# A change to a kernel

A Trainium2 kernel in Tile for eight cores. Each change is traced through the code before it is run; then its result is given, and at the end why.

## The inputs

From the reference program:

~~~python
kernel_name = 'mk_adj_preln_d4_adj_r2_5a9217'
~~~

The reference program's inputs, by name, type and shape, before any split over the cores:

~~~text
x: bfloat16 [2048, 128]
adj: bfloat16 [2048, 2048]
L0_gnn_weight: bfloat16 [128, 128]
L0_gnn_att_weight: bfloat16 [4, 64]
L2_gnn_W: bfloat16 [3, 128, 128]
L3_gnn_W: bfloat16 [128, 128]
L3_gnn_a: bfloat16 [1, 256]
~~~

## The kernel

This version passes the check below. Lines that stand in the diff are not repeated here, as marked.

~~~python
from concourse import mybir
import concourse.bass as bass
from concourse.masks import make_identity
BF = mybir.dt.bfloat16
F32 = mybir.dt.float32
OP = mybir.AluOpType
ACTF = mybir.ActivationFunctionType
AX = mybir.AxisListType
# ... lines 9 to 18 stand in the diff
    nc = tc.nc
    x, adj = ins["x"], ins["adj"]
    out = outs[0]
    PE, DVE, ACT = mybir.EngineType.PE, mybir.EngineType.DVE, mybir.EngineType.Activation
    with tc.sbuf_pool(name="sb", bufs=1) as sb, tc.sbuf_pool(name="wk", bufs=2) as wk, \
            tc.psum_pool(name="ps", bufs=1) as ps, tc.manual_schedule(engines={PE, DVE, ACT}):
        def psbig():
            return ps.tile([128, 2, 512], F32, name="pbig", tag="big", bufs=2)
        def psmm(shape, dt=F32):
            return ps.tile(shape, dt, name="pmm", tag="mm", bufs=2)
        def behind(ld, trig):
            tc.add_manual_dep(ld.ins, trig.ins.name, mybir.DependencyInfo(mybir.DependencyClass.Sync, mybir.DependencyReason.DATA),
# ... lines 31 to 41 stand in the diff
        arv = adj[bass.ds(pid * 256, 256), :].rearrange("(p t) j -> p t j", t=2)
# ... lines 43 to 53 stand in the diff
        ident = sb.tile([128, 128], BF, name="ident")
# ... lines 55 to 81 stand in the diff
                (recv,) = cc.sems
# ... lines 83 to 101 stand in the diff
        nc.gpsimd.tensor_tensor(out=tmp[:], in0=wext[:, 0:128].rearrange("p (h o) -> p h o", h=4).unsqueeze(1).to_broadcast([128, 2, 4, 32]),
                                in1=attb[:].rearrange("p h s o -> p s h o"), op=OP.mult)
        st = wk.tile([128, 2, 6], F32, name="st")
        mv = wk.tile([128, 2, 2], F32, name="mv")
        ls = wk.tile([128, 2], F32, name="ls")
        rs = wk.tile([128, 2], F32, name="rs")
        xc = wk.tile([128, 2, 128], F32, name="xc")
        for t in range(2):
            nc.vector.bn_stats(out=st[:, t], in_=xb[:, t])
        for t in range(2):
            nc.vector.bn_aggr(out=mv[:, t], in_=st[:, t])
        nc.scalar.activation(ls[:], mv[:, :, 1], ACTF.Ln, bias=epst[:, 0:1])
# ... lines 114 to 193 stand in the diff
            pbs[R] = psbig()
            for t in range(2):
                nc.tensor.matmul(pbs[R][:, t], mrow[:, t, R * 256 + 1:(R + 1) * 256:2], diag[:, t].rearrange("p h i -> p (h i)"),
                                 start=True, stop=True, skip_group_check=True)
        def relu(R):
            ea = wk.tile([128, 4, 2, 128], BF, name="ea", bufs=3)
            eas[R] = ea
            for h in range(4):
                src = pbs[R][:, :, h * 128:(h + 1) * 128]
                if h == 3 and R in DHELP:
                    nc.vector.tensor_scalar(out=ea[:, h], in0=src, scalar1=gn[:, R, h:h + 1], scalar2=0.0, op0=OP.add, op1=OP.max)
# ... lines 205 to 227 stand in the diff
                             start=first[t], stop=False, skip_group_check=True)
            first[t] = False
        def attC(R, t, last=False):
            for h in range(4):
# ... lines 232 to 297 stand in the diff
        acol = sb.tile([128, 8, 2, 256], BF, name="acol")
        acv = adj[:, bass.ds(pid * 256, 256)].rearrange("(r p t) i -> p r t i", r=8, t=2)
        for r in range(8):
            behind(nc.sync.dma_start(out=acol[:, r], in_=acv[:, r]), trigb)
        w2 = sb.tile([128, 3, 128], BF, name="w2")
        behind(nc.sync.dma_start(out=w2[:], in_=ins["L2_gnn_W"][:, :, :].rearrange("k o c -> o k c")), trigb)
        w3 = sb.tile([128, 128], BF, name="w3")
        behind(nc.sync.dma_start(out=w3[:], in_=ins["L3_gnn_W"][:, :]), trigb)
        a3 = sb.tile([128, 2, 128], BF, name="a3")
        behind(nc.sync.dma_start(out=a3[:].rearrange("p s o -> p (s o)"), in_=ins["L3_gnn_a"][:, :].to_broadcast([128, 256])), trigb)
        x1 = sb.tile([128, 2, 128], F32, name="x1")
# ... lines 309 to 399 stand in the diff
        for t in range(2):
# ... lines 401 to 450 stand in the diff
                                 start=(c == 0 and j % 2 == 0), stop=(c == 15), skip_group_check=True)
        pY = ps.tile([128, 2, 128], F32, name="pY", tag="acc1")
        a3ts = {}
        def finish(R, pn, js):
            lo, n = js[0] * 256, len(js) * 256
            sl = slice(lo, lo + n)
            if R not in a3ts:
                a3ts[R] = wk.tile([128, 512], BF, name="a3t")
            sq = wk.tile([128, 512], F32, name="sq")
            nc.scalar.activation(sq[:, sl], pn, ACTF.Square)
            nc.scalar.activation(sq[:, sl], sq[:, sl], ACTF.Ln, bias=epst[:, 1:2])
            rc = wk.tile([128, 512], BF, name="rc")
            nc.scalar.activation(rc[:, sl], sq[:, sl], ACTF.Exp, scale=-1.0)
            dT = wk.tile([128, 2, 256], BF, name="dT")
            for tj in js:
                nc.vector.tensor_scalar(out=dT[:, tj], in0=qr3[:], scalar1=sc(R, 2, tj), scalar2=1.0, op0=OP.mult, op1=OP.max)
            dn = wk.tile([128, 512], BF, name="dn")
            nc.vector.tensor_tensor(out=dn[:, sl], in0=pn, in1=dT[:].rearrange("p a b -> p (a b)")[:, sl], op=OP.mult)
            nc.vector.tensor_tensor(out=a3ts[R][:, sl], in0=dn[:, sl], in1=rc[:, sl], op=OP.mult)
        def ymm(R, js):
            for tj in js:
                for t in range(2):
                    nc.tensor.matmul(pY[:, t], a3ts[R][:, tj * 256 + t * 128:tj * 256 + (t + 1) * 128],
                                     evx[:, R, tj * 128:(tj + 1) * 128],
                                     start=(R == 0 and tj == 0 and t == 0), stop=(R == 7 and tj == 1), skip_group_check=True)
        pns = {}
        for R in range(4, 8):
            pn = psmm([128, 2, 256])
            pns[R] = pn
            for tj in range(2):
                for c in range(16):
                    nc.tensor.matmul(pn[:, tj], den3[c][:, R, tj * 128:(tj + 1) * 128], at[:, c // 2, c % 2],
                                     start=(c == 0 and tj == 0), stop=(c == 15), skip_group_check=True)
                if R == 4 and tj == 0:
                    finish(0, g1[0][:, 0], (0, 1))
                if R == 4 and tj == 1:
                    finish(1, g1[0][:, 1], (0, 1))
                    ymm(0, (0, 1))
                if R == 5 and tj == 0:
                    finish(2, g1[1][:, 0], (0, 1))
                    ymm(1, (0, 1))
                if R == 5 and tj == 1:
                    finish(3, g1[1][:, 1], (0, 1))
                    ymm(2, (0, 1))
                if R == 6 and tj == 0:
                    finish(4, pns[4][:].rearrange("p a b -> p (a b)"), (0, 1))
                    ymm(3, (0, 1))
                if R == 6 and tj == 1:
                    finish(5, pns[5][:].rearrange("p a b -> p (a b)"), (0, 1))
                    ymm(4, (0, 1))
                if R == 7 and tj == 0:
                    finish(6, pns[6][:].rearrange("p a b -> p (a b)"), (0, 1))
                    finish(7, pn[:, 0], (0,))
                    ymm(5, (0, 1))
        ymm(6, (0, 1))
        finish(7, pn[:, 1], (1,))
        ymm(7, (0,))
# ... lines 508 to 527 stand in the diff
~~~

## The check

Each version is built for the chip and then run in the instruction-level simulator with its race detector on. The run must end, and the outputs must be finite and agree with the reference within bounds. A version can fail by a data race, a semaphore race, a deadlock, NaN or inf, wrong values, a read of memory that it has not written, or a refusal by the build. The simulator fills memory that was never written with NaN and refuses most reads of bytes that still belong to an earlier tile. Tile gives a tile its slot at its first write; tiles of one tag take their slots in the order in which the code first writes them, while other ready work may be reordered; a deadlock over slots is found when the kernel is built. The race detector takes semaphore waits and drains, with what follows from them, as order. Queue order serves between TensorE's matmuls and transposes, except in the row-tile case below; on another engine it does not order a compute instruction's write after an earlier compute instruction's read, whatever the distance. It also counts as data races, when nothing orders them, two engines on one PSUM bank and 32-partition quadrant, reads included; two matmuls from different row tiles of one tiling mode into one bank and quadrant; and two Pool instructions in which different Q7 cores both read or both write the same 16 partitions, the cores being counted from each operand's start partition. A wait on an engine's compute instruction covers its earlier compute instructions. Most reads of SBUF or PSUM bytes last written under another tensor's name are refused, padding included.

## Change 1, to the kernel above

~~~diff
--- before.py
+++ after.py
@@ -9,10 +9,11 @@
 GROUPS = [list(range(8))]
 H = 4
 EPS = 1e-5
-NW0, NW1, NW2A, NW2, NW3, NW4A, NW4, NW5A, NW5 = 6, 3, 3, 6, 9, 3, 6, 3, 8
-DHELP = (1, 3, 5, 7)
+NWS, NW3, NW4, NW5A, NW5 = 8, 4, 6, 3, 5
+DHELP = (1, 5, 7)
 POOLR = (0, 2, 4, 6)
 LIM = 40.0
+TINY = 1e-30
 def input_shard_spec():
     return {"x": (("core_a", "core_b", "hbm"), None)}
 def kernel(tc, ins, outs):
@@ -31,11 +32,11 @@
                               reason="load behind the send")
         xb = sb.tile([128, 2, 128], BF, name="xb")
         nc.sync.dma_start(out=xb[:], in_=x[:, :].rearrange("(p t) f -> p t f", t=2))
+        attb = sb.tile([128, 4, 2, 32], BF, name="attb")
+        nc.sync.dma_start(out=attb[:].rearrange("p h s o -> p (h s o)"),
+                          in_=ins["L0_gnn_att_weight"][:, :].rearrange("(u h) o -> u (h o)", u=1).to_broadcast([128, 256]))
         wext = sb.tile([128, 136], BF, name="wext")
         nc.scalar.dma_start(out=wext[:, 0:128], in_=ins["L0_gnn_weight"][:, :])
-        attb = sb.tile([128, 4, 2, 32], BF, name="attb")
-        nc.scalar.dma_start(out=attb[:].rearrange("p h s o -> p (h s o)"),
-                            in_=ins["L0_gnn_att_weight"][:, :].rearrange("(u h) o -> u (h o)", u=1).to_broadcast([128, 256]))
         nc.scalar.preload_act_table_set("natural_log_exp_and_others")
         pid = nc.sync.partition_id()
         arow = sb.tile([128, 2, 2048], BF, name="arow")
@@ -43,11 +44,16 @@
         for q in range(2):
             for t in range(2):
                 nc.sync.dma_start(out=arow[:, t, q * 1024:(q + 1) * 1024], in_=arv[:, t, q * 1024:(q + 1) * 1024])
+        wz = sb.tile([128, 512], BF, name="wz")
+        nc.vector.memset(wz[:], 0.0)
         epst = sb.tile([128, 2], F32, name="epst")
         nc.vector.memset(epst[:, 0:1], EPS)
         nc.vector.memset(epst[:, 1:2], 1e-30)
         ones = sb.tile([128, 128], BF, name="ones")
         nc.vector.memset(ones[:], 1.0)
+        tinyb = sb.tile([128, 4, 33], BF, name="tinyb")
+        nc.vector.memset(tinyb[:], 0.0)
+        nc.vector.memset(tinyb[:, :, 32], TINY / 128)
         evbf = sb.tile([128, 8 * 396 + 64], BF, name="evb")
         nc.vector.memset(evbf[:, 8 * 396:], 0.0)
         evb = evbf[:, 0:8 * 396].rearrange("p (r f) -> p r f", r=8)
@@ -55,27 +61,34 @@
         make_identity(nc, ident[:])
         identf = sb.tile([128, 128], F32, name="identf")
         make_identity(nc, identf[:])
-        def ln_a(src, t, st, mv):
-            nc.vector.bn_stats(out=st[:, t], in_=src[:, t])
-            nc.vector.bn_aggr(out=mv[:, t], in_=st[:, t])
-        def ln_tiles(src, dst, ts):
+        def after(a, b):
+            tc.add_manual_dep(a.ins, b.ins.name, mybir.DependencyInfo(mybir.DependencyClass.NoSync, mybir.DependencyReason.SCHED_ONLY),
+                              reason="queue order")
+        def ln2(pre, src, dst):
             st = wk.tile([128, 2, 6], F32, name="st")
             mv = wk.tile([128, 2, 2], F32, name="mv")
             ls = wk.tile([128, 2], F32, name="ls")
             rs = wk.tile([128, 2], F32, name="rs")
             xc = wk.tile([128, 2, 128], F32, name="xc")
-            lo, hi = ts[0], ts[-1] + 1
-            for t in ts:
-                nc.vector.bn_stats(out=st[:, t], in_=src[:, t])
-            for t in ts:
-                nc.vector.bn_aggr(out=mv[:, t], in_=st[:, t])
-            nc.scalar.activation(ls[:, lo:hi], mv[:, lo:hi, 1], ACTF.Ln, bias=epst[:, 0:1])
-            nc.scalar.activation(rs[:, lo:hi], ls[:, lo:hi], ACTF.Exp, scale=-0.5)
-            for t in ts:
-                nc.vector.tensor_scalar(out=xc[:, t], in0=src[:, t], scalar1=mv[:, t, 0:1], scalar2=0.0,
-                                        op0=OP.subtract, op1=OP.max)
-            for t in ts:
+            def sub(t):
+                nc.vector.tensor_scalar(out=xc[:, t], in0=src[:, t], scalar1=mv[:, t, 0:1], scalar2=0.0, op0=OP.subtract, op1=OP.max)
+            def scale(t):
                 nc.vector.tensor_scalar_mul(dst[:, t], xc[:, t], rs[:, t:t + 1])
+            def rstd(t):
+                nc.scalar.activation(ls[:, t:t + 1], mv[:, t, 1:2], ACTF.Ln, bias=epst[:, 0:1])
+                nc.scalar.activation(rs[:, t:t + 1], ls[:, t:t + 1], ACTF.Exp, scale=-0.5)
+            pre(0)
+            nc.vector.bn_stats(out=st[:, 0], in_=src[:, 0])
+            nc.vector.bn_aggr(out=mv[:, 0], in_=st[:, 0])
+            rstd(0)
+            sub(0)
+            pre(1)
+            nc.vector.bn_stats(out=st[:, 1], in_=src[:, 1])
+            scale(0)
+            nc.vector.bn_aggr(out=mv[:, 1], in_=st[:, 1])
+            rstd(1)
+            sub(1)
+            scale(1)
         def allgather(every, mine):
             m = mine if len(mine.shape) == 2 else mine.rearrange("p a b -> p (a b)")
             with tc.collective(replica_groups=GROUPS, shared_outs=[every], sems=1) as cc:
@@ -83,19 +96,19 @@
                 inc = cc.remote_dma_broadcast_einops(every, m, remote_sem=recv, repeat="R p f -> S p R f")
                 cc.wait_inc(recv, inc, acquire=[every])
                 return cc.last_trigger
-        def transpose2(src, dst):
-            pt = psmm([128, 2, 128], BF)
-            for t in range(2):
-                nc.tensor.transpose(pt[:, t], src[:, t], ident[:])
-            nc.vector.tensor_copy(dst[:], pt[:])
+        def allgather2(every, mine):
+            with tc.collective(replica_groups=GROUPS, shared_outs=every, sems=2) as cc:
+                incs = [cc.remote_dma_broadcast_einops(e, m, remote_sem=s, repeat="R p f -> S p R f")
+                        for e, m, s in zip(every, mine, cc.sems)]
+                for e, s, inc in zip(every, cc.sems, incs):
+                    cc.wait_inc(s, inc, acquire=[e])
+                return cc.last_trigger
         def warm(n, src=None):
             pw_ = psbig()
             for _ in range(n):
-                nc.tensor.matmul(pw_[:, 0], ident[:], at[:, 0].rearrange("p a b -> p (a b)") if src is None else src, start=True, stop=True,
-                                 skip_group_check=True)
-        def after(a, b):
-            tc.add_manual_dep(a.ins, b.ins.name, mybir.DependencyInfo(mybir.DependencyClass.NoSync, mybir.DependencyReason.SCHED_ONLY),
-                              reason="queue order")
+                nc.tensor.matmul(pw_[:, 0], ident[:] if src is None else ones[:], at[:, 0].rearrange("p a b -> p (a b)") if src is None else src,
+                                 start=True, stop=True, skip_group_check=True)
+        warm(NWS, wz[:])
         h0 = sb.tile([128, 2, 128], BF, name="h0")
         wa = sb.tile([128, 2, 4], F32, name="wa")
         tmp = wk.tile([128, 2, 4, 32], F32, name="watmp", bufs=1)
@@ -114,80 +127,89 @@
         nc.scalar.activation(rs[:], ls[:], ACTF.Exp, scale=-0.5)
         for t in range(2):
             nc.vector.tensor_scalar(out=xc[:, t], in0=xb[:, t], scalar1=mv[:, t, 0:1], scalar2=0.0, op0=OP.subtract, op1=OP.max)
+        for t in range(2):
+            nc.vector.tensor_scalar_mul(h0[:, t], xc[:, t], rs[:, t:t + 1])
         nc.vector.tensor_reduce(out=wa[:], in_=tmp[:], axis=AX.X, op=OP.add)
-        for t in range(2):
-            nc.vector.tensor_scalar_mul(h0[:, t], xc[:, t], rs[:, t:t + 1])
         nc.vector.tensor_copy(wext[:, 128:136], wa[:].rearrange("p s h -> p (s h)"))
         mrow = sb.tile([128, 2, 2048], BF, name="mrow")
-        mdeg = sb.tile([128, 2, 2], F32, name="mdeg")
         def mask_rows(q, t):
             nc.vector.tensor_scalar(out=mrow[:, t, q * 1024:(q + 1) * 1024], in0=arow[:, t, q * 1024:(q + 1) * 1024],
-                                    scalar1=0.0, scalar2=0.0, op0=OP.is_gt, op1=OP.add, accum_out=mdeg[:, t, q:q + 1])
+                                    scalar1=0.0, scalar2=None, op0=OP.is_gt)
+        mt = sb.tile([128, 8, 2, 256], BF, name="mt")
+        colps = {}
+        def cols_t(srct, q):
+            pt = psmm([128, 2, 2, 256], BF)
+            colps[q] = pt
+            for rr in range(2):
+                for tj in range(2):
+                    for t in range(2):
+                        nc.tensor.transpose(pt[:, rr, tj, t * 128:(t + 1) * 128],
+                                            srct[:, t, (2 * q + rr) * 256 + tj:(2 * q + rr + 1) * 256:2], ident[:])
+        def cols_e(dst, q, act):
+            if act:
+                nc.scalar.copy(dst[:, 2 * q:2 * q + 2], colps[q][:])
+            else:
+                nc.vector.tensor_copy(dst[:, 2 * q:2 * q + 2], colps[q][:])
         paya = sb.tile([128, 18], F32, name="paya")
+        pcl = paya[:, 2:18].rearrange("p (t h) -> p t h", t=2)
         h0T = sb.tile([128, 2, 128], BF, name="h0T")
         pt0 = psmm([128, 2, 128], BF)
         for t in range(2):
             nc.tensor.transpose(pt0[:, t], h0[:, t], ident[:])
-        nc.scalar.activation(h0T[:], pt0[:], ACTF.Copy, accum_out=paya[:, 9:10])
-        pwh = psmm([128, 2, 136])
+        nc.scalar.activation(h0T[:], pt0[:], ACTF.Copy, accum_out=paya[:, 0:1])
+        pwh = ps.tile([128, 2, 136], F32, name="pwh", tag="acc1")
         for t in range(2):
             nc.tensor.matmul(pwh[:, t], h0T[:, t], wext[:], start=(t == 0), stop=(t == 1), skip_group_check=True)
         mask_rows(0, 0)
-        pcl = sb.tile([128, 2, 8], F32, name="pcl")
-        nc.vector.tensor_scalar(out=pcl[:], in0=pwh[:, :, 128:136], scalar1=LIM, scalar2=-LIM, op0=OP.min, op1=OP.max)
-        nc.vector.tensor_copy(paya[:, 10:18].rearrange("p (t h) -> p t h", t=2), pcl[:, :, 4:8])
-        nc.vector.tensor_copy(paya[:, 0:8].rearrange("p (t h) -> p t h", t=2), pwh[:, :, 132:136])
-        nc.vector.tensor_reduce(out=paya[:, 8:9], in_=pwh[:, :, 128:136], axis=AX.XY, op=OP.max, apply_absolute_value=True)
+        nc.vector.tensor_scalar(out=pcl, in0=pwh[:, :, 128:136], scalar1=LIM, scalar2=-LIM, op0=OP.min, op1=OP.max)
+        nc.vector.tensor_reduce(out=paya[:, 1:2], in_=pwh[:, :, 128:136], axis=AX.XY, op=OP.max, apply_absolute_value=True)
         eva = sb.tile([128, 8, 18], F32, name="eva")
-        allgather(eva[:], paya[:])
         payb = sb.tile([128, 396], BF, name="payb")
         payD = payb[:, 0:264].rearrange("p (t h o) -> p t h o", t=2, h=4)
         payC = payb[:, 264:396].rearrange("p (h o) -> p h o", h=4)
         ec = sb.tile([128, 3, 4], F32, name="ec")
         rf = sb.tile([128, 2, 4], F32, name="rf")
-        nc.scalar.activation(ec[:, 0:2], pcl[:, :, 4:8], ACTF.Exp, scale=0.2)
-        nc.scalar.activation(ec[:, 2], pcl[:, 1, 4:8], ACTF.Exp)
-        nc.scalar.activation(rf[:], pcl[:, :, 0:4], ACTF.Exp, scale=0.8)
-        nc.scalar.copy(payD[:, :, :, 32], ec[:, 0:2])
-        nc.scalar.copy(payC[:, :, 32], ec[:, 2])
-        whv = pwh[:, :, 0:128].rearrange("p t (h o) -> p t h o", h=4)
+        diag = sb.tile([128, 2, 4, 128], BF, name="diag")
+        with tc.collective(replica_groups=GROUPS, shared_outs=[eva[:], evb], sems=2) as cc:
+            ra, rb = cc.sems
+            ia = cc.remote_dma_broadcast_einops(eva[:], paya[:], remote_sem=ra, repeat="R p f -> S p R f")
+            nc.scalar.activation(ec[:, 0:2], pcl[:, :, 4:8], ACTF.Exp, scale=0.2)
+            nc.scalar.activation(ec[:, 2], pcl[:, 1, 4:8], ACTF.Exp)
+            nc.scalar.activation(rf[:], pcl[:, :, 0:4], ACTF.Exp, scale=0.8)
+            nc.scalar.copy(payD[:, :, :, 32], ec[:, 0:2])
+            nc.scalar.copy(payC[:, :, 32], ec[:, 2])
+            whv = pwh[:, :, 0:128].rearrange("p t (h o) -> p t h o", h=4)
+            nc.vector.tensor_tensor(out=payD[:, :, :, 0:32], in0=whv, in1=ec[:, 0:2].unsqueeze(3).to_broadcast([128, 2, 4, 32]), op=OP.mult)
+            nc.vector.tensor_tensor(out=payC[:, :, 0:32], in0=whv[:, 1], in1=ec[:, 2].unsqueeze(2).to_broadcast([128, 4, 32]), op=OP.mult)
+            for h in range(4):
+                nc.vector.tensor_scalar_mul(diag[:, 0, h], ident[:], rf[:, 0, h:h + 1])
+            ib = cc.remote_dma_broadcast_einops(evb, payb[:], remote_sem=rb, repeat="R p f -> S p R f")
+            trigb = cc.last_trigger
+            dgi = nc.gpsimd.affine_select(out=diag[:, 1], in_=rf[:, 1].unsqueeze(2).to_broadcast([128, 4, 128]), compare_op=OP.is_equal,
+                                          fill=0.0, base=0, pattern=[[0, 4], [-1, 128]], channel_multiplier=1)
+            after(dgi, trigb)
+            cc.wait_inc(ra, ia, acquire=[eva[:]])
+            cc.wait_inc(rb, ib, acquire=[evb])
+        mask_rows(0, 1)
+        cols_t(mrow, 0)
+        cols_e(mt, 0, False)
+        payw = sb.tile([128, 136], F32, name="payw")
+        nc.scalar.copy(payw[:, 0:128].bitcast(BF).rearrange("p (t f) -> p t f", t=2), pwh[:, :, 0:128])
+        nc.scalar.copy(payw[:, 128:136].rearrange("p (t h) -> p t h", t=2), pwh[:, :, 132:136])
         praw = sb.tile([128, 2, 4], F32, name="praw")
-        nc.vector.tensor_copy(praw[:], pwh[:, :, 128:132])
-        nc.vector.tensor_tensor(out=payD[:, :, :, 0:32], in0=whv, in1=ec[:, 0:2].unsqueeze(3).to_broadcast([128, 2, 4, 32]), op=OP.mult)
-        nc.vector.tensor_tensor(out=payC[:, :, 0:32], in0=whv[:, 1], in1=ec[:, 2].unsqueeze(2).to_broadcast([128, 4, 32]), op=OP.mult)
-        trigb = allgather(evb, payb[:])
-        payw = sb.tile([128, 2, 128], BF, name="payw")
-        nc.scalar.copy(payw[:], pwh[:, :, 0:128])
-        diag = sb.tile([128, 2, 4, 128], BF, name="diag")
+        nc.scalar.copy(praw[:], pwh[:, :, 128:132])
         rrow = sb.tile([128, 4, 256], BF, name="rrow")
-        for t in range(2):
-            for h in range(4):
-                if t == 0:
-                    nc.vector.tensor_scalar_mul(diag[:, t, h], ident[:], rf[:, t, h:h + 1])
-                else:
-                    nc.scalar.mul(diag[:, t, h], ident[:], rf[:, t, h:h + 1])
-        mask_rows(0, 1)
-        for t in range(2):
-            prr = ps.tile([128, 4, 128], F32, name="prr", tag=f"acc{t}")
-            nc.tensor.matmul(prr[:].rearrange("p h i -> p (h i)"), ones[:], diag[:, t].rearrange("p h i -> p (h i)"), start=True, stop=True)
-            nc.scalar.copy(rrow[:, :, t * 128:(t + 1) * 128], prr[:])
-        mt = sb.tile([128, 8, 2, 256], BF, name="mt")
-        def mask_cols(q, act):
-            pt = psmm([128, 2, 2, 256], BF)
-            for rr in range(2):
-                for tj in range(2):
-                    for t in range(2):
-                        nc.tensor.transpose(pt[:, rr, tj, t * 128:(t + 1) * 128],
-                                            mrow[:, t, (2 * q + rr) * 256 + tj:(2 * q + rr + 1) * 256:2], ident[:])
-            if act:
-                nc.scalar.copy(mt[:, 2 * q:2 * q + 2], pt[:])
-            else:
-                nc.vector.tensor_copy(mt[:, 2 * q:2 * q + 2], pt[:])
+        prr = psbig()
+        for t in range(2):
+            nc.tensor.matmul(prr[:, t], ones[:], diag[:, t].rearrange("p h i -> p (h i)"), start=True, stop=True, skip_group_check=True)
+            nc.scalar.copy(rrow[:, :, t * 128:(t + 1) * 128], prr[:, t].rearrange("p (h i) -> p h i", h=4))
         gg = sb.tile([128, 8, 4], F32, name="gg")
         gn = sb.tile([128, 8, 4], F32, name="gn")
-        nc.scalar.activation(gg[:], eva[:, :, 10:14], ACTF.Exp, scale=0.8)
         nc.scalar.activation(gn[:], eva[:, :, 14:18], ACTF.Exp, scale=-0.8)
+        nc.scalar.activation(gg[:], eva[:, :, 6:10], ACTF.Exp, scale=0.8)
+        mask_rows(1, 0)
         nc.vector.tensor_scalar(out=gn[:], in0=gn[:], scalar1=-1.0, scalar2=None, op0=OP.mult)
+        mask_rows(1, 1)
         pat = [ps.tile([128, 4, 96], F32, name=f"pat{t}", tag=f"acc{t}") for t in range(2)]
         pbs, ems, eas, emi = {}, {}, {}, {}
         def dg(R):
@@ -205,23 +227,22 @@
                 else:
                     nc.scalar.activation(ea[:, h], src, ACTF.Relu, bias=gn[:, R, h:h + 1])
         def vmask(R):
-            ev = wk.tile([128, 4, 256], BF, name="ev", bufs=3)
+            ev = wk.tile([128, 4, 256], BF, name="ev", bufs=4)
             for h in range(4):
                 nc.vector.tensor_scalar(out=ev[:, h], in0=rrow[:, h], scalar1=gg[:, R, h:h + 1], scalar2=1.0,
                                         op0=OP.mult, op1=OP.max)
-            em = wk.tile([128, 4, 256], BF, name="em", bufs=3)
+            em = wk.tile([128, 4, 256], BF, name="em", bufs=4)
             ems[R] = em
             eng = nc.gpsimd if R in POOLR else nc.vector
             emi[R] = eng.tensor_tensor(out=em[:], in0=ev[:], in1=mt[:, R, 0].unsqueeze(1).to_broadcast([128, 4, 256]), op=OP.mult)
             if R in POOLR:
                 after(emi[R], trigb)
         first = [True, True]
-        def attD(R, t, last=False):
+        def attD(R, t):
             sl = slice(t * 128, (t + 1) * 128)
             for h in range(4):
                 nc.tensor.matmul(pat[t][:, h], ems[R][:, h, sl], evb[:, R, h * 33:h * 33 + 96],
-                                 start=first[t] and h == 0, stop=last and h == 3, skip_group_check=True)
-            first[t] = False
+                                 start=False, stop=False, skip_group_check=True)
         def mpay(R, t):
             sl = slice(t * 128, (t + 1) * 128)
             nc.tensor.matmul(pat[t][:, :, 0:33], mt[:, R, 1, sl], evb[:, R, 132:264].rearrange("p (h o) -> p h o", h=4),
@@ -232,66 +253,49 @@
                 o = R * 396 + 264 + h * 33
                 nc.tensor.matmul(pat[t][:, h], eas[R][:, h, t], evbf[:, o:o + 96],
                                  start=False, stop=last and h == 3, skip_group_check=True)
-        def ordD(R):
-            for t in range(2):
-                attD(R, t)
-        def ordC(R):
-            for t in range(2):
-                mpay(R, t)
-                attC(R, t)
-        mask_cols(0, False)
+        hs = sb.tile([128, 1], F32, name="hs")
+        hsr = sb.tile([128, 128], BF, name="hsr")
+        flg = sb.tile([128, 1], F32, name="flg")
+        evw = sb.tile([128, 8, 136], F32, name="evw")
+        VO = [0, 2, 1, 4, 3, 6, 5, 7]
+        AO = {0: (), 1: (1,), 2: (0,), 3: (3, 2), 4: (), 5: (5, 4), 6: (6,), 7: (7,)}
         dg(0)
         dg(1)
+        cols_t(mrow, 1)
         vmask(0)
-        mask_rows(1, 0)
-        vmask(1)
-        mask_rows(1, 1)
-        mask_cols(1, False)
+        cols_e(mt, 1, False)
         vmask(2)
-        emp = sb.tile([128, 2], F32, name="emp")
-        hs = sb.tile([128, 1], F32, name="hs")
-        hsr = sb.tile([128, 128], BF, name="hsr")
-        meanb = sb.tile([128, 4, 33], BF, name="meanb")
-        dge = sb.tile([128, 2, 128], BF, name="dge")
-        flg = sb.tile([128, 1], F32, name="flg")
-        evw = sb.tile([128, 8, 256], BF, name="evw")
-        DPOS = {0: (), 1: (1,), 2: (0,), 3: (3,), 4: (2,), 5: (5,), 6: (4,), 7: (7, 6)}
         for R in range(8):
             relu(R)
-            if R + 3 < 8 and R != 0:
-                vmask(R + 2)
-            elif R in (5, ):
-                vmask(R + 2)
-            if R in (0, 2):
-                mask_cols(2 + R // 2, False)
-            for r in DPOS[R]:
-                if R < 7:
-                    ordD(r)
+            if R == 0:
+                vmask(VO[2])
+            if R in (0, 1):
+                cols_t(mrow, 2 + R)
+                cols_e(mt, 2 + R, R == 1)
+            if R + 3 < 8:
+                vmask(VO[R + 3])
             if R < 7:
-                ordC(R)
-            if R + 2 < 8:
-                dg(R + 2)
-            if R == 2:
-                nc.vector.tensor_tensor(out=emp[:], in0=mdeg[:, :, 0], in1=mdeg[:, :, 1], op=OP.add)
-                nc.vector.tensor_scalar(out=emp[:], in0=emp[:], scalar1=0.0, scalar2=None, op0=OP.is_equal)
-                nc.vector.tensor_reduce(out=hs[:], in_=eva[:, :, 9], axis=AX.X, op=OP.add)
-                nc.vector.tensor_scalar(out=hsr[:], in0=hs[:].to_broadcast([128, 128]), scalar1=1.0 / 2048.0, scalar2=None, op0=OP.mult)
                 for t in range(2):
-                    nc.vector.tensor_scalar_mul(dge[:, t], ident[:], emp[:, t:t + 1])
-                nc.vector.memset(meanb[:, :, 32], 1.0)
-                nc.vector.tensor_reduce(out=flg[:], in_=eva[:, :, 8], axis=AX.X, op=OP.max)
-                pmean = psmm([128, 128])
-                nc.tensor.matmul(pmean[:], hsr[:], wext[:, 0:128], start=True, stop=True)
-                nc.vector.tensor_copy(meanb[:, :, 0:32], pmean[:].rearrange("p (h o) -> p h o", h=4))
-            if R == 4:
+                    mpay(R, t)
+                    attC(R, t)
+                if R + 2 < 8:
+                    dg(R + 2)
+                for r in AO[R]:
+                    for t in range(2):
+                        attD(r, t)
+            if R == 3:
+                nc.vector.tensor_reduce(out=hs[:], in_=eva[:, :, 0], axis=AX.X, op=OP.add)
+                nc.vector.tensor_scalar(out=hsr[:], in0=hs[:].to_broadcast([128, 128]), scalar1=TINY / 2048.0, scalar2=None, op0=OP.mult)
                 for t in range(2):
-                    nc.tensor.matmul(pat[t][:, :, 0:33], dge[:, t], meanb[:], start=False, stop=False, skip_group_check=True)
-        for t in range(2):
-            for r in DPOS[7]:
+                    nc.tensor.matmul(pat[t][:, :, 0:33], ones[:], tinyb[:], start=False, stop=False, skip_group_check=True)
+                    nc.tensor.matmul(pat[t][:, :, 0:32], hsr[:], wext[:, 0:128].rearrange("p (h o) -> p h o", h=4),
+                                     start=False, stop=False, skip_group_check=True)
+                nc.vector.tensor_reduce(out=flg[:], in_=eva[:, :, 1], axis=AX.X, op=OP.max)
+        for t in range(2):
+            for r in AO[7]:
                 attD(r, t)
             mpay(7, t)
             attC(7, t, True)
-        warm(NW0, mrow[:, 0, 0:512])
         trigw = allgather(evw[:], payw[:])
         after(trigw, emi[2])
         after(emi[4], trigw)
@@ -309,91 +313,91 @@
         h1 = sb.tile([128, 2, 128], BF, name="h1")
         den = sb.tile([128, 2, 4], F32, name="den")
         att = sb.tile([128, 2, 4, 32], F32, name="att")
-        for t in range(2):
+        def attdiv(t):
             nc.vector.reciprocal(den[:, t], pat[t][:, :, 32])
             nc.vector.tensor_tensor(out=att[:, t], in0=pat[t][:, :, 0:32], in1=den[:, t].unsqueeze(2).to_broadcast([128, 4, 32]), op=OP.mult)
-        for t in range(2):
+        def res0(t):
+            attdiv(t)
             nc.vector.tensor_add(x1[:, t], xb[:, t], att[:, t].rearrange("p h o -> p (h o)"))
-            ln_tiles(x1, h1, (t,))
+        ln2(res0, x1, h1)
+        ev1 = [sb.tile([128, 8, 128], BF, name=f"ev1{t}") for t in range(2)]
+        allgather2([e[:] for e in ev1], [h1[:, t] for t in range(2)])
         at = sb.tile([128, 8, 2, 256], BF, name="at")
-        def adj_cols(q, act):
-            pt = psmm([128, 2, 2, 256], BF)
-            for rr in range(2):
-                for tj in range(2):
-                    for t in range(2):
-                        nc.tensor.transpose(pt[:, rr, tj, t * 128:(t + 1) * 128],
-                                            arow[:, t, (2 * q + rr) * 256 + tj:(2 * q + rr + 1) * 256:2], ident[:])
-            if act:
-                nc.scalar.copy(at[:, 2 * q:2 * q + 2], pt[:])
-            else:
-                nc.vector.tensor_copy(at[:, 2 * q:2 * q + 2], pt[:])
-        ev1 = sb.tile([128, 8, 256], BF, name="ev1")
-        allgather(ev1[:], h1[:])
-        adj_cols(0, True)
-        adj_cols(1, False)
-        pdeg = psmm([128, 2, 96])
+        pdeg = ps.tile([128, 2, 96], F32, name="pdeg", tag="acc0")
         for t in range(2):
             for c in range(16):
                 nc.tensor.matmul(pdeg[:, t], acol[:, c // 2, c % 2, t::2], ones[:, 0:96],
                                  start=(t == 0 and c == 0), stop=(c == 15), skip_group_check=True)
         idg = sb.tile([128, 2], F32, name="idg")
         dz = sb.tile([128, 2], F32, name="dz")
+        cols_t(arow, 0)
+        cols_e(at, 0, True)
         nc.vector.tensor_scalar(out=dz[:], in0=pdeg[:, :, 0], scalar1=0.0, scalar2=None, op0=OP.is_equal)
         nc.vector.tensor_add(idg[:], pdeg[:, :, 0], dz[:])
         nc.vector.reciprocal(idg[:], idg[:])
         nc.vector.tensor_scalar(out=dz[:], in0=dz[:], scalar1=-1.0, scalar2=1.0, op0=OP.mult, op1=OP.add)
         nc.vector.tensor_mul(idg[:], idg[:], dz[:])
+        cols_t(arow, 1)
+        cols_e(at, 1, False)
         w2T = sb.tile([128, 3, 128], BF, name="w2T")
-        pw = psmm([128, 3, 128], BF)
+        pw = ps.tile([128, 3, 128], BF, name="pw", tag="acc1")
         for k in range(3):
             nc.tensor.transpose(pw[:, k], w2[:, k], ident[:])
         w2f = sb.tile([128, 3, 128], F32, name="w2f")
+        x2 = sb.tile([128, 2, 128], F32, name="x2")
+        h2 = sb.tile([128, 2, 128], BF, name="h2")
+        p1 = [psmm([128, 128]) for t in range(2)]
+        for tj in range(2):
+            for t in range(2):
+                for r in range(8):
+                    nc.tensor.matmul(p1[t][:], acol[:, r, tj, t::2], ev1[tj][:, r],
+                                     start=(tj == 0 and r == 0), stop=(tj == 1 and r == 7))
+        def res1(t):
+            nc.vector.scalar_tensor_tensor(out=x2[:, t], in0=p1[t][:], scalar=idg[:, t:t + 1], in1=x1[:, t],
+                                           op0=OP.mult, op1=OP.add)
+        ln2(res1, x2, h2)
+        ev2 = [sb.tile([128, 8, 128], BF, name=f"ev2{t}") for t in range(2)]
+        allgather2([e[:] for e in ev2], [h2[:, t] for t in range(2)])
+        cols_t(arow, 2)
+        cols_e(at, 2, True)
+        cols_t(arow, 3)
+        cols_e(at, 3, False)
+        h2T = sb.tile([128, 2, 128], BF, name="h2T")
+        pt2 = psmm([128, 2, 128], BF)
+        for t in range(2):
+            nc.tensor.transpose(pt2[:, t], h2[:, t], ident[:])
+        nc.scalar.copy(h2T[:], pt2[:])
         nc.vector.tensor_copy(w2f[:], pw[:])
-        nc.vector.tensor_sub(w2T[:, 0], w2f[:, 0], w2f[:, 2])
         nc.vector.tensor_copy(w2T[:, 1], w2f[:, 1])
         nc.vector.tensor_scalar_mul(w2T[:, 2], w2f[:, 2], 2.0)
-        warm(NW1)
-        x2 = sb.tile([128, 2, 128], F32, name="x2")
-        h2 = sb.tile([128, 2, 128], BF, name="h2")
-        for t in range(2):
-            p1 = psmm([128, 128])
-            for c in range(16):
-                nc.tensor.matmul(p1[:], acol[:, c // 2, c % 2, t::2], ev1[:, c // 2, (c % 2) * 128:(c % 2 + 1) * 128],
-                                 start=(c == 0), stop=(c == 15))
-            nc.vector.scalar_tensor_tensor(out=x2[:, t], in0=p1[:], scalar=idg[:, t:t + 1], in1=x1[:, t],
-                                           op0=OP.mult, op1=OP.add)
-            ln_tiles(x2, h2, (t,))
-        ev2 = sb.tile([128, 8, 256], BF, name="ev2")
-        allgather(ev2[:], h2[:])
-        h2T = sb.tile([128, 2, 128], BF, name="h2T")
-        transpose2(h2, h2T)
-        adj_cols(2, True)
-        adj_cols(3, False)
-        warm(NW2)
+        nc.vector.tensor_sub(w2T[:, 0], w2f[:, 0], w2f[:, 2])
         w3a = sb.tile([128, 2], F32, name="w3a")
         tmp3 = wk.tile([128, 2, 128], F32, name="tmp3", bufs=1)
-        nc.vector.tensor_tensor(out=tmp3[:], in0=w3[:].unsqueeze(1).to_broadcast([128, 2, 128]), in1=a3[:], op=OP.mult)
+        nc.gpsimd.tensor_tensor(out=tmp3[:], in0=w3[:].unsqueeze(1).to_broadcast([128, 2, 128]), in1=a3[:], op=OP.mult)
+        pT = psmm([128, 256])
+        for r in range(8):
+            nc.tensor.matmul(pT[:], ev2[0][:, r], at[:, r, 0], start=(r == 0), stop=False, skip_group_check=True)
+        for t in range(2):
+            for r in range(8):
+                nc.tensor.matmul(pT[:, t * 128:(t + 1) * 128], ev2[1][:, r], at[:, r, 1, t * 128:(t + 1) * 128],
+                                 start=False, stop=(r == 7), skip_group_check=True)
+        t1T = sb.tile([128, 2, 128], BF, name="t1T")
+        pV = psmm([128, 2, 128])
+        v = sb.tile([128, 2, 128], BF, name="v")
+        nc.vector.tensor_copy(t1T[:, 0], pT[:, 0:128])
+        nc.scalar.copy(t1T[:, 1], pT[:, 128:256])
+        for t in range(2):
+            nc.tensor.matmul(pV[:, t], t1T[:, t], w2T[:, 2], start=(t == 0), stop=(t == 1), skip_group_check=True)
+        nc.vector.tensor_copy(v[:, 0], pV[:, 0])
+        nc.scalar.copy(v[:, 1], pV[:, 1])
+        ev3 = [sb.tile([128, 8, 128], BF, name=f"ev3{t}") for t in range(2)]
+        allgather2([e[:] for e in ev3], [v[:, t] for t in range(2)])
         nc.vector.tensor_reduce(out=w3a[:], in_=tmp3[:], axis=AX.X, op=OP.add)
         w3e = sb.tile([128, 130], BF, name="w3e")
         nc.vector.tensor_copy(w3e[:, 0:128], w3[:])
         nc.vector.tensor_copy(w3e[:, 128:130], w3a[:])
         w3r = sb.tile([128, 2, 128], BF, name="w3r")
         nc.vector.tensor_copy(w3r[:], w3a[:].unsqueeze(2).to_broadcast([128, 2, 128]))
-        pT = psmm([128, 256])
-        for c in range(16):
-            nc.tensor.matmul(pT[:], ev2[:, c // 2, (c % 2) * 128:(c % 2 + 1) * 128], at[:, c // 2, c % 2],
-                             start=(c == 0), stop=(c == 15))
-        t1T = sb.tile([128, 2, 128], BF, name="t1T")
-        nc.vector.tensor_copy(t1T[:, 0], pT[:, 0:128])
-        nc.scalar.copy(t1T[:, 1], pT[:, 128:256])
-        pV = psmm([128, 2, 128])
-        for t in range(2):
-            nc.tensor.matmul(pV[:, t], t1T[:, t], w2T[:, 2], start=(t == 0), stop=(t == 1), skip_group_check=True)
-        v = sb.tile([128, 2, 128], BF, name="v")
-        nc.vector.tensor_copy(v[:, 0], pV[:, 0])
-        nc.scalar.copy(v[:, 1], pV[:, 1])
-        ev3 = sb.tile([128, 8, 256], BF, name="ev3")
-        allgather(ev3[:], v[:])
         x3 = sb.tile([128, 2, 128], F32, name="x3")
         h3 = sb.tile([128, 2, 128], BF, name="h3")
         p2 = [psmm([128, 128]) for t in range(2)]
@@ -401,50 +405,53 @@
             nc.tensor.matmul(p2[t][:], h2T[:, t], w2T[:, 0], start=True, stop=False)
             nc.tensor.matmul(p2[t][:], t1T[:, t], w2T[:, 1], start=False, stop=False)
         warm(NW3)
-        for t in range(2):
-            for c in range(16):
-                nc.tensor.matmul(p2[t][:], at[:, c // 2, c % 2, t * 128:(t + 1) * 128],
-                                 ev3[:, c // 2, (c % 2) * 128:(c % 2 + 1) * 128], start=False, stop=(c == 15))
+        for tj in range(2):
+            for t in range(2):
+                for r in range(8):
+                    nc.tensor.matmul(p2[t][:], at[:, r, tj, t * 128:(t + 1) * 128], ev3[tj][:, r],
+                                     start=False, stop=(tj == 1 and r == 7))
+        def res2(t):
             nc.vector.tensor_add(x3[:, t], p2[t][:], x2[:, t])
-            ln_tiles(x3, h3, (t,))
-        warm(NW4A)
+        ln2(res2, x3, h3)
+        warm(2)
         h3T = sb.tile([128, 2, 128], BF, name="h3T")
-        transpose2(h3, h3T)
-        pay4 = sb.tile([128, 134], F32, name="pay4")
-        h3Tf = h3T[:].rearrange("p t f -> p (t f)")
+        pay4 = sb.tile([128, 2, 67], F32, name="pay4")
         prc = ps.tile([128, 2, 256], F32, name="prc", tag="acc0")
-        for s in range(2):
-            nc.tensor.matmul(prc[:, s], w3r[:, s], h3Tf, start=(s == 0), stop=(s == 1), skip_group_check=True)
-        pxw = psmm([128, 2, 130])
-        for t in range(2):
+        pxw = ps.tile([128, 2, 130], F32, name="pxw", tag="acc1")
+        for t in range(2):
+            pt3 = psmm([128, 128], BF)
+            nc.tensor.transpose(pt3[:], h3[:, t], ident[:])
+            nc.vector.tensor_copy(h3T[:, t], pt3[:])
+            nc.tensor.matmul(prc[:, 0, t * 128:(t + 1) * 128], w3r[:, 0], h3T[:, t], start=(t == 0), stop=(t == 1), skip_group_check=True)
             nc.tensor.matmul(pxw[:, t], h3T[:, t], w3e[:], start=(t == 0), stop=(t == 1), skip_group_check=True)
-        nc.scalar.activation(pay4[:, 0:128].bitcast(BF), prc[:, 0], ACTF.Exp, scale=0.99)
-        sc4 = pay4[:, 128:134].rearrange("p (s t) -> p s t", s=3)
-        nc.scalar.activation(sc4[:, 0], pxw[:, :, 129], ACTF.Exp)
-        nc.scalar.activation(sc4[:, 1], pxw[:, :, 129], ACTF.Exp, scale=0.01)
-        nc.scalar.activation(sc4[:, 2], pxw[:, :, 128], ACTF.Exp, scale=0.99)
-        ev4 = sb.tile([128, 8, 134], F32, name="ev4")
-        allgather(ev4[:], pay4[:])
+            nc.scalar.activation(pay4[:, t, 0:64].bitcast(BF), prc[:, 0, t * 128:(t + 1) * 128], ACTF.Exp, scale=0.99)
+            nc.scalar.activation(pay4[:, t, 64:65], pxw[:, t, 129:130], ACTF.Exp)
+            nc.scalar.activation(pay4[:, t, 65:66], pxw[:, t, 129:130], ACTF.Exp, scale=0.01)
+            nc.scalar.activation(pay4[:, t, 66:67], pxw[:, t, 128:129], ACTF.Exp, scale=0.99)
+        ev4 = sb.tile([128, 8, 2, 67], F32, name="ev4")
+        allgather2([ev4[:, :, t] for t in range(2)], [pay4[:, t] for t in range(2)])
         xw = sb.tile([128, 2, 128], BF, name="xw")
         nc.vector.tensor_copy(xw[:], pxw[:, :, 0:128])
         evx = sb.tile([128, 8, 256], BF, name="evx")
         allgather(evx[:], xw[:])
+        for t in range(2):
+            nc.tensor.matmul(prc[:, 1, t * 128:(t + 1) * 128], w3r[:, 1], h3T[:, t], start=False, stop=(t == 1), skip_group_check=True)
         qr3 = sb.tile([128, 256], BF, name="qr3")
         nc.scalar.activation(qr3[:], prc[:, 1], ACTF.Exp, scale=0.99)
         warm(NW4)
         def sc(R, k, t):
-            return ev4[:, R, 128 + k * 2 + t:129 + k * 2 + t]
+            return ev4[:, R, t, 64 + k:65 + k]
         DTAGS = {0: "arow", 1: "mrow", 2: "mt", 3: "acol", 4: "evb"}
         den3 = []
         g1 = [psbig() for _ in range(2)]
-        brow = ev4[:].bitcast(BF)[:, :, 0:256]
+        brow = ev4[:].rearrange("p r t f -> p (r t) f")[:, :, 0:64].bitcast(BF)
         for c in range(16):
             if c % 2 == 0:
                 dpair = sb.tile([128, 2, 8, 256], BF, name=f"den3_{c}", tag=DTAGS.get(c // 2, f"den3_{c}"))
             d = dpair[:, c % 2]
             den3.append(d)
-            nc.vector.tensor_scalar(out=d, in0=brow, scalar1=sc(c // 2, 0, c % 2), scalar2=sc(c // 2, 1, c % 2),
-                                    op0=OP.mult, op1=OP.max)
+            nc.vector.tensor_scalar(out=d.rearrange("p r (t f) -> p (r t) f", t=2), in0=brow, scalar1=sc(c // 2, 0, c % 2),
+                                    scalar2=sc(c // 2, 1, c % 2), op0=OP.mult, op1=OP.max)
             for j in range(8):
                 nc.tensor.matmul(g1[j // 4][:, (j % 4) // 2, (j % 2) * 256:(j % 2 + 1) * 256],
                                  d[:, j // 2, (j % 2) * 128:(j % 2 + 1) * 128], at[:, c // 2, c % 2],
@@ -508,20 +515,22 @@
         warm(NW5A)
         ymm(7, (1,))
         y = sb.tile([128, 2, 128], BF, name="y")
-        nc.vector.tensor_scalar_mul(y[:, 0], pY[:, 0], sc4[:, 1, 0:1])
-        nc.scalar.mul(y[:, 1], pY[:, 1], sc4[:, 1, 1:2])
-        ev5 = sb.tile([128, 8, 256], BF, name="ev5")
-        allgather(ev5[:], y[:])
+        nc.vector.tensor_scalar_mul(y[:, 0], pY[:, 0], pay4[:, 0, 65:66])
+        nc.scalar.mul(y[:, 1], pY[:, 1], pay4[:, 1, 65:66])
+        ev5 = [sb.tile([128, 8, 128], BF, name=f"ev5{t}") for t in range(2)]
+        allgather2([e[:] for e in ev5], [y[:, t] for t in range(2)])
         warm(NW5)
         xo = sb.tile([128, 2, 128], BF, name="xo")
-        for t in range(2):
-            p3 = psmm([128, 128])
-            for c in range(16):
-                nc.tensor.matmul(p3[:], at[:, c // 2, c % 2, t * 128:(t + 1) * 128],
-                                 ev5[:, c // 2, (c % 2) * 128:(c % 2 + 1) * 128], start=(c == 0), stop=(c == 15))
-            nc.vector.tensor_add(xo[:, t], p3[:], x3[:, t])
-        ev6 = sb.tile([128, 8, 256], BF, name="ev6")
-        allgather(ev6[:], xo[:])
-        ov = out[:, :].rearrange("(r p t) f -> p r (t f)", r=8, t=2)
+        p3 = [psmm([128, 128]) for t in range(2)]
+        for tj in range(2):
+            for t in range(2):
+                for r in range(8):
+                    nc.tensor.matmul(p3[t][:], at[:, r, tj, t * 128:(t + 1) * 128], ev5[tj][:, r],
+                                     start=(tj == 0 and r == 0), stop=(tj == 1 and r == 7))
+        for t in range(2):
+            nc.vector.tensor_add(xo[:, t], p3[t][:], x3[:, t])
+        ev6 = sb.tile([128, 8, 2, 128], BF, name="ev6")
+        allgather2([ev6[:, :, t] for t in range(2)], [xo[:, t] for t in range(2)])
+        ov = out[:, :].rearrange("(r p t) f -> p r t f", r=8, t=2)
         nc.sync.dma_start(out=ov[:, 0:4], in_=ev6[:, 0:4])
         nc.scalar.dma_start(out=ov[:, 4:8], in_=ev6[:, 4:8])
~~~

### Trace

1. Diff, in order.
- Constants: `NWS=8`, DHELP drops 3, `TINY` added.
- `attb` moves to the sync queue; `wz` and `tinyb` are new.
- `ln2` replaces `ln_tiles`; `allgather2` sends two halves on two semaphores; `warm` takes `ones` when given a source.
- Payload A is relaid; `pwh` moves to tag acc1; payloads A and B share one collective; `diag[:,1]` comes from Pool; `prr` moves to tag big.
- `ev`/`em` get 4 buffers, with orders `VO` and `AO`; the `emp`/`dge`/`meanb` fallback becomes `tinyb`/`hsr`.
- `ev1`, `ev2`, `ev3`, `ev5` become pairs; `ev4` and `ev6` gain a t axis; `p1` and `p3` are paired; `pdeg`, `pw`, `pxw` move to acc tags.

2. Early warm: `warm(NWS, wz[:])` runs before `at` exists. The conditional evaluates `at[...]` only when `src is None`, so no name error arises. `wz` and `ones` are both memset above it. The operand `wz` is 512 columns, one bank of the two-bank `pbig`.

3. Payload A layout: column 0 is the h0T accumulator, column 1 the maximum, columns 2..17 `pcl` as (t, 8). For t=0, columns 4:8 land at 6..9, which is `eva[:, :, 6:10]`; for t=1 they land at 14..17, which is `eva[:, :, 14:18]`. All 18 columns are written before the send. `hs` reads column 0 and `flg` column 1, as written.

4. Payload B: `payD` covers 0..263 with column 32 from ScalarE and 0:32 from VectorE; `payC` covers 264..395. These writes stand before the second broadcast, inside the collective. `ec` reads `pcl` in SBUF, local, so it waits for no receive. `wait_inc` for both comes at the end, and eva/evb are read only afterwards. The affine select keeps p − i = 0, so it gives the same diagonal; it reads and writes SBUF, legal on Pool.

5. PSUM count: big 2×2 banks, mm 2, acc0 and acc1, eight in all. On acc1: `pwh`, then `pat1`, `pw`, `pxw`, `pY`. Does `pwh` still have readers when `pat1` starts? Its last are the ScalarE copies to `payw` and `praw`, traced before `mpay(0,1)`, and none depends on `pat`. On acc0: `pat0`, `pdeg`, `prc`. `pdeg` waits for `attdiv(0)`, already traced; `prc` waits for the `dz`/`idg` reads. The rotation holds.

6. Accumulation bits in `pat`. `attD` now has `start=False` throughout. At R=0 `AO[0]=()`, so the first matmul for each t is `mpay(0,t)` with `start=first[t]`, true once. By the Trainium skill's PSUM page that clears the whole bank's bits on the quadrants written, so columns 33..95 are overwritten by the first `attC` matmul that names them. The tiny matmuls at R=3 add. `AO` covers 1, 0, 3, 2, 5, 4, 6, 7: each neighbour block once.

7. Mask availability. q=0 is copied before the loop, q=1 before `vmask(2)`, q=2 at R=0 before `vmask(4)`, q=3 at R=1 on ScalarE before `vmask(6)` at R=2. `cols_t(mrow,2)` follows `mask_rows(1,*)`. Every `mt` read has its writer.

8. Slots of `em`. Write order is 0, 2 before the loop; 1, 4 at R=0; 3 at R=1; 6 at R=2; 5 at R=3; 7 at R=4. Four slots serve the first four.
- em3 on VectorE at R=1 needs one release. `attD(1)` at R=1 requires `relu(1)`, whose VectorE part precedes `vmask(3)`, and em1, already made. It can run.
- em6 on Pool takes the slot after `attD(0)` at R=2; `relu(2)` is ScalarE only.
- em5 on VectorE at R=3 needs a third release, `attD(3)`; em3 is done and `relu(3)` is ScalarE only now that 3 left DHELP. Open.
- em7 on VectorE at R=4 needs a fourth: `attD(2)`, also at R=3.

9. Would em7 instead be tied to the slot of the fourth tile, em4? `attD(4)` comes at R=5 behind `attC(5)`, which needs `relu(5)`'s VectorE part, queued after `vmask(7)`: that would be a cycle. But slots come from a free pool, and by R=4 seven tiles have been written and 0, 1, 2, 3 released, so three are live. A free slot exists without em4's, so there is no cycle on this reading.

10. Pool edges: `after(trigw, emi[2])`, then `after(emi[4], trigw)`. `trigw` needs `payw`, filled on ScalarE before the loop, and emi[2], which is second in the tag. em4 is the fourth and takes an unused slot; nothing in `trigw` needs a later loop result. `ev` with four slots: ev3 waits for some earlier `emi`, and ev7 for releases among ev0, ev2, ev1 and later, all obtainable.

11. `payw` is 136 fp32: 128 hold 256 bf16, 128:136 the raw scores. Whole row written, and `evw` matches.

12. Fallback numbers: 128 ones times `TINY/128` gives 1e-30 in column 32; `hsr` gives 1e-30 times the mean row in 0:32. An empty row divides to the mean; others shift negligibly. 1e-30/128 ≈ 8e-33 is in bf16 range.

13. `ln2`: `pre(0)`, statistics, `rstd(0)`, `sub(0)`, then `pre(1)` and so on; each `scale(t)` follows its `rstd(t)`. No cross-half wait loops back.

14. mm pairs: `p1[0]`, `p1[1]` hold both slots; `cols_t(arow,2)` then needs `res1(0)`, traced earlier. `p2` follows `pT` and `pV`, both read out by then. `p3` follows the `pn` tiles, whose last reader is `finish(7, pn[:,1])`. `pT`: the wide tj=0 pass starts the bank and the halves add.

15. `prc`/`pxw`: t=0 starts, t=1 has clear bits and overwrites; ScalarE's read of half 0 against the PE write of half 1 in the same bank is serialised by Tile's bank tracking. `prc[:,1]` with `start=False` finds clear bits, because only `prc[:,0]` columns were written.

16. `ev4` is (r, t, 67): `brow` merges (r t) with a stride of 67 and takes 64 fp32 as 128 bf16, 16×128 = 2048, matching `d`. `sc` reads 64+k, written as Exp, Exp 0.01, Exp 0.99. `pay4[:, t, 65:66]` matches the old index 1. `ev6` halves interleave as (r, t, f), matching `ov`.

17. SBUF grows by about 4 KiB for ev/em, 1 KiB for `wz` and a few hundred bytes, against removals; the growth is small. No removed helper is still called in the printed lines.

18. Weighing: the riskiest new dependency is em7's slot at R=4, closed by `attD(2)` in `AO[3]`. Next come the strided halves of `ev4` and `ev6`, each with its own semaphore and acquire. No fault was established; a pass is expected, a slot deadlock being the likeliest alternative.

Verdict before the run: it passes the check (chance of passing: 77 in 100).

### Result

The version passed the check.

## Why change 1 passed

A near version read memory that it had not written, or went out of bounds:

~~~text
concourse.bass_interp.WorkerFailure: Worker process crashed during simulation: 4 (exit code 1), 5 (exit code 1), 6 (exit code 1), 7 (exit code 1)
Worker 4 raised RuntimeError: Attempt to read data for sbuf tensor mt_172 (id: 26) accessed memory that's uninitialized
(The other workers' errors are in this exception's `raised`, and on stderr.)
~~~

From that version to this one:

~~~diff
--- before.py
+++ after.py
@@ -270,9 +270,9 @@
             if R == 0:
                 vmask(VO[2])
+            if R in (0, 1):
+                cols_t(mrow, 2 + R)
+                cols_e(mt, 2 + R, R == 1)
             if R + 3 < 8:
                 vmask(VO[R + 3])
-            if R in (0, 2):
-                cols_t(mrow, 2 + R // 2)
-                cols_e(mt, 2 + R // 2, R == 2)
             if R < 7:
                 for t in range(2):
~~~

The near version broke at the mask feed. `vmask(r)` reads `mt[:, r, 0]`, and `cols_e(mt, q, ...)` writes only blocks 2q and 2q+1. With `VO = [0, 2, 1, 4, 3, 6, 5, 7]`, trip R=0 runs `vmask(VO[2])`, block 1, and then `vmask(VO[3])`, block 4. Blocks 4 and 5 come only from q=2.

The passing code puts `if R in (0, 1):` with `cols_t(mrow, 2 + R)` and `cols_e(mt, 2 + R, R == 1)` before `vmask(VO[R + 3])`. So q=2 is written before block 4 is read at R=0. Likewise q=3 is written at R=1, a trip before `vmask(VO[5])` reads block 6 at R=2.

The near version filled q=2 after `vmask(VO[R + 3])` at R=0, and q=3 only at R=2, again after that call. Its `vmask(4)` therefore read block 4 of `mt` before any writer of that block was traced. The message names `mt_172` as uninitialized; it does not name the block, but in the code block 4 is the first one read without a writer and block 6 the second.

The rule comes from the message and the check: most reads of memory never written are refused, and this read of `mt` is one of them. Tile orders a read after writers already traced, so a later-traced writer cannot supply it. The old kernel was safe because its `vmask(4)` came at R=2, after `mask_cols(2 + R // 2, False)` at R=0.

On a chip. No chip run of this version is shown, and a pass in the simulator leaves that open.

The trace in hindsight. Step 7 decided it: it placed q=2 before `vmask(4)` and q=3 a trip before `vmask(6)`, exactly the order the near version lacked. Step 18 ranked em7's slot as the riskiest dependency instead; the near run shows the mask order was a live risk.

Recounted: `em` is first written as 0, 2, 1, 4, 3, 6, 5, 7, so four slots leave four tiles needing releases, and before em7 the live ones are 4, 6 and 5.

The pass bears out step 8's count of releases and step 9's conditional reading on slots: the build found no deadlock. Step 9 did rest on a free-pool reading of the builder. Step 15's reliance on bank tracking is consistent with a clean run.

To carry over. When a change reorders or advances consumers of a buffer filled block by block, tabulate for each trip which block is read and which earlier-traced line wrote it; a producer placed later in the same trip does not count.
